# A change to a kernel

A Trainium2 kernel in raw Bass. Each change is traced through the code before it is run; then its result is given, and at the end why.

## The inputs

From the reference program:

~~~python
kernel_name = 'mk_hybrid_d1_jaxref_r8_7ec2b7'
~~~

The reference program's inputs, by name, type and shape:

~~~text
L0_attn_a_x: float32 [16, 512, 128]
L0_attn_a_W_qkv: float32 [384, 128]
L0_attn_a_b_qkv: float32 [384]
L0_attn_a_W_out: float32 [128, 128]
L0_attn_a_b_out: float32 [128]
L0_attn_a_W_gate: float32 [128, 128]
L0_attn_a_b_gate: float32 [128]
L0_attn_a_scale_gain: float32 [11, 16]
L0_attn_a_W_qscale: float32 [11, 8]
L0_attn_a_identity_bypass: float32 [16]
L0_attn_b_A: float32 [128, 128]
L0_attn_b_B: float32 [128, 128]
L0_attn_b_C: float32 [128, 128]
L0_attn_b_gamma: float32 [128]
L0_attn_b_beta: float32 [128]
L0_ffn_Wg: float32 [8, 128]
L0_ffn_W1: float32 [8, 128, 512]
L0_ffn_b1: float32 [8, 512]
L0_ffn_W2: float32 [8, 512, 128]
L0_ffn_b2: float32 [8, 128]
~~~

## The kernel

This version passes the check below. Parts that the changes do not touch are left out, as marked.

~~~python
from collections import namedtuple
from contextlib import ExitStack
import numpy as np
import concourse.bass as bass
from concourse import mybir
F32 = mybir.dt.float32
F32R = mybir.dt.float32r
I32 = mybir.dt.int32
ACT = mybir.ActivationFunctionType
ALU = mybir.AluOpType
X_AXIS = mybir.AxisListType.X
ds = bass.ds
P = 128
NB, NT, D, H, NS, NE, NH = 16, 512, 128, 16, 11, 8, 512
# ... lines 15 to 17 left out
CT = 32
CW = CT * NB
TPC = CW // P
CHUNKS = NT // CT
HC = NH // P
EPS = 1e-5
D4 = [0.4829629131445341, 0.8365163037378079, 0.2241438680420134, -0.1294095225512604]
PACK = 8
Job = namedtuple("Job", "units chunks tiles slots")
def job(first, second=()):
    units = [(0, c) for c in first] + [(1, c) for c in second]
    tiles = len(units) * TPC
    return Job(units, len(units), tiles, tiles + NE - 1)
JOB = [job(range(0, 4)), job(range(4, 7)), job(range(7, 10), range(0, 1)), job(range(10, 13), range(1, 2)),
       job(range(13, 15), range(2, 4)), job(range(15, 16), range(4, 6)), job((), range(6, 12)), job((), range(12, 16))]
JOBS = len(JOB)
CHUNKS_BEFORE = [sum(x.chunks for x in JOB[:n]) for n in range(JOBS + 1)]
TILES_BEFORE = [sum(x.tiles for x in JOB[:n]) for n in range(JOBS + 1)]
SLOTS_BEFORE = [sum(x.slots for x in JOB[:n]) for n in range(JOBS + 1)]
WORDS = [-(-x.slots // PACK) for x in JOB]
WORDS_BEFORE = [sum(WORDS[:n]) for n in range(JOBS + 1)]
PREPS, SLOTS = CHUNKS_BEFORE[JOBS], SLOTS_BEFORE[JOBS]
GT, ST = max(x.tiles for x in JOB), max(x.slots for x in JOB)
JOB_OF_PREP = [n for n, x in enumerate(JOB) for _ in range(x.chunks)]
JOB_OF_SLOT = [n for n, x in enumerate(JOB) for _ in range(x.slots)]
# ... lines 43 to 49 stand in the diff
SLOT_BANK = [4, 5, 2, 3]
WIDE_JOB = 4
WIDE = SLOTS_BEFORE[WIDE_JOB]
def place(s):
    if s < WIDE:
        return s % 2
    return [2, 3, WIDE % 2, 1 - WIDE % 2][(s - WIDE) % 4]
def parts(s):
    return HC if s >= WIDE else 2
def prior(s):
    return next((m for m in range(s - 1, max(s - 5, -1), -1) if place(m) == place(s)), -1)
def uses(s):
    return sum(1 for m in range(s + 1) if place(m) == place(s))
TOGETHER = 3
LIMIT_SCATTER, LIMIT_GATHER = 4, 3
POW = [1 << m for m in range(9)]
TRI = [3 << m for m in range(8)]
PAD = CW
RING = 13
NPROD, NTERM = 7, 4
Shift = namedtuple("Shift", "g m steps")
def active(i):
    last = CT * (i + 1) - 1
    g0 = [m for m in range(8) if POW[m] <= last]
    g1 = [m for m in range(8) if TRI[m] <= last]
    return g0, g1, POW[8] <= last
def products(i):
    g0, g1, g2 = active(i)
# ... lines 78 to 80 left out
def terms(i):
    g0, g1, g2 = active(i)
    out = [Shift(None, 0, 0)] + [Shift(0, m, POW[m]) for m in g0] + [Shift(1, m, TRI[m]) for m in g1[::-1]]
    return out + ([Shift(2, 0, POW[8])] if g2 else [])
def batches(i):
    g0, g1, g2 = active(i)
    out, at = [], 0
    for ms in (g0, g1):
        for odd in range(2):
            n = len([m for m in ms if m % 2 == odd])
            out.append(range(at, at + n))
            at += n
    return [x for x in out if len(x)]
def batch_of(i, j):
    return next(b for b, x in enumerate(batches(i)) if j in x)
def last_batch(i, g):
    return max(b for b, x in enumerate(batches(i)) if products(i)[x[0]].g == g)
def farthest(shifts):
    return next(j for j, s in enumerate(shifts) if s.steps == TRI[7])
def halves(i, g):
    n = len(active(i)[g])
    return [min(4, n)] + ([n - 4] if n > 4 else [])
def last_term(i, g=None):
    return max(j for j, s in enumerate(terms(i)) if g is None or s.g == g)
def window(i, steps):
    at = CW * i - NB * steps
    return PAD + (at - RING * CW if at >= (RING - 1) * CW and i >= RING else at)
# ... lines 108 to 121 stand in the diff
        before = i - 1
# ... lines 123 to 345 stand in the diff
    out, end = {}, 0.0
    reader = {b: None for b in (1, 2, 3, 4, 5, 6, 7)}
    for key in ORDER["PE"]:
# ... lines 349 to 355 stand in the diff
            out[key] = int((BEGIN[key] - best[0]) * FILL_SHARE / FILL_US), best[1], best[2]
        if what == "turn":
            reader.pop(SLOT_BANK[place(n)])
        elif what == "result" and k == parts(n) - 1:
            reader[SLOT_BANK[place(n)]] = "yadd", n, 0
        elif what == "rT":
            reader.pop(6 + n % 2)
        elif what == "ry":
            reader[6 + n % 2] = "rres", n, 0
        elif what == "qproj":
            reader[1] = "product", n, len(products(n)) - 1
        elif what == "reduce" and k == 0:
            reader.pop(2)
# ... lines 369 to 375 stand in the diff
    return PLACE[what, n, k] + 1
def taken_before(what, n, k=0):
    return TURN[what, n, k]
def in_turn(what, n, k=0):
    return TURN[what, n, k] + 1
C_ID, C_UP, C_SEL = 0, 128, 256
C_REV = C_SEL + 64
C_KT = C_REV + NE
C_SI = C_KT + GT
C_PW = C_SI + ST
C_KEPT = C_PW + ST
C_BLK = C_KEPT
C_HM = C_BLK + P
C_ESEL = C_HM + H
C_ALL = C_ESEL + 4 * P
def constants():
    c = np.zeros((P, C_ALL), np.float32)
    k = np.arange(P)
    c[:, C_ID:C_ID + P] = np.eye(P)
    c[:, C_UP:C_UP + P] = k[:, None] < k[None, :]
    c[:, C_BLK:C_BLK + P] = k[:, None] // HD == k[None, :] // HD
    for s in range(2):
# ... lines 398 to 406 left out
class Steps:
# ... lines 408 to 413 left out
    def wait(self, n=None):
        self.eng.wait_ge(self.sem, self.n if n is None else n)
def build(nc, a, consts, out):
    with ExitStack() as ctx:
# ... lines 418 to 424 left out
        K = sb("K", [P, PAD + RING * CW])
        V = sb("V", [P, PAD + RING * CW])
        cst = sb("cst", [P, C_KEPT])
        esel = sb("esel", [P, 4 * P], F32R)
        b1T = sb("b1T", [P, NE * HC])
# ... lines 430 to 456 left out
        term = [sb(f"term{j}", [P, CW]) for j in range(NTERM)]
        xn = term[3]
        made = sb("made", [P, NPROD * CW])
        prod = [made[:, j * CW:(j + 1) * CW] for j in range(NPROD)]
        w = TPC * H * NS
        gains, gmax, gsum = made[:, 0:w], made[:, w:w + TPC * H], made[:, w + TPC * H:w + 2 * TPC * H]
        w8 = made[:, w + 2 * TPC * H:w + 3 * TPC * H]
# ... lines 464 to 467 left out
        w2 = sb("w2", [P, NE * HC * D])
        xsb = [sb(f"xsb{u}", [P, P]) for u in range(X_RING)]
        xTb = [sb(f"xTb{u}", [P, P]) for u in range(2)]
        hT = [sb(f"hT{u}", [P, HC * P]) for u in range(2)]
# ... lines 472 to 493 left out
        late = PAD + 6 * CW
        wload, small, srows = V[:, late:late + 8 * D], V[:, late + 8 * D:late + 10 * D], V[0:NS, late + 10 * D:late + 11 * D]
        eload = V[:, late + 11 * D:late + 15 * D]
        bload = V[:, late + 15 * D:late + 16 * D + H]
# ... lines 498 to 510 left out
        S = {n: sem(n) for n in names}
        x_in = [sem(f"x_in{j}") for j in range(4)]
        xs_in = [sem(f"xs_in{u}") for u in range(X_RING)]
        w1_in = [sem(f"w1_in{u}") for u in range(W_RING)]
        w1_late_in = [sem(f"w1_late_in{u}") for u in range(LATE_RING)]
# ... lines 516 to 534 left out
        def first_matrix(n):
            late = n - SLOTS_BEFORE[LATE_JOB]
# ... lines 537 to 552 left out
        def _(sp):
# ... lines 554 to 571 left out
            for what, n, k in ORDER["SP"]:
                if what == "loadw":
                    late = n - SLOTS_BEFORE[LATE_JOB]
                    ring = LATE_RING if late >= 0 else W_RING
                    sp.wait_ge(S["tiles_ready"], JOB_OF_SLOT[n] + 1)
                    if late == 0:
                        sp.wait_ge(S["products_ready"], nth("product", CHUNKS - 1, len(products(CHUNKS - 1)) - 1))
                    elif n >= W_RING and not 0 < late < LATE_RING:
                        sp.wait_ge(S["hidden_ready"], nth("hidden", n - ring, parts(n - ring) - 1))
                    e = sp.value_load(te_i[:, n:n + 1], min_val=0, max_val=NE - 1)
                    buf, landed, _ = first_matrix(n)
                    sp.dma_start(buf, a["W1"][ds(e, 1), :, :].rearrange("a d h -> (a d) h")).then_inc(landed, 16)
                elif what == "loadx":
# ... lines 585 to 588 left out
                    if n >= X_RING:
                        sp.wait_ge(S["x_turned"], nth("turn", n - X_RING))
                    sp.dma_start(xsb[n % X_RING][:], xs[j % 2][s * P:(s + 1) * P, :]).then_inc(xs_in[n % X_RING], 16)
                elif what == "store":
                    j = JOB_OF_SLOT[n]
                    s = n - SLOTS_BEFORE[j]
                    sp.wait_ge(S["y_ready"], nth("yadd", n))
                    if j >= 2:
                        sp.wait_ge(S["y_added"], nth("gadd", CHUNKS_BEFORE[j - 1] - 1))
                    sp.dma_start(ys[j % 2][s * P:(s + 1) * P, :], ysb[place(n)][:]).then_inc(ys_out[place(n)], 16)
                elif what == "outst":
                    g = n * TPC + k
                    sp.wait_ge(S["y_added"], nth("gadd", PREP_OF[1, n]))
# ... lines 602 to 604 left out
        def _(pool):
# ... lines 606 to 633 left out
            for what, n, k in ORDER["POOL"]:
                if what == "xmom":
                    lo, hi = STATS_GROUP[n]
                    pool.wait_ge(S["x_stats"], nth("xstats", hi - 1))
                    moments(xraw[:, 0:(hi - lo) * TPC * 6], xrs[:, lo * TPC:hi * TPC], xnm[:, lo * TPC:hi * TPC],
                            (hi - lo) * TPC).then_inc(S["x_moments"], 1)
                elif what == "add":
                    pool.wait_ge(S["terms_ready"], nth("term", n, k))
                    if k > 1:
                        pool.wait_ge(S["terms_added"], nth("add", n, k - 1))
                    elif n:
                        pool.wait_ge(S["bank0_filled"], in_turn("out", n - 1))
                    nc.gpsimd.tensor_tensor(acc[:], acc[:] if k > 1 else term[0][:], term[k % NTERM][:],
                                            ALU.add).then_inc(S["terms_added"], 1)
                elif what == "gmul":
                    pool.wait_ge(S["sums_inverted"], nth("grecip", n))
# ... lines 650 to 652 left out
                elif what == "pmom":
                    pool.wait_ge(S["p_stats"], nth("pstats", n))
                    if n >= 2:
                        pool.wait_ge(S["p_xn"], nth("pnorm", n - 2, TPC - 1))
                    moments(praw[n % 2][:], prs[n % 2][:], pnm[n % 2][:], TPC).then_inc(S["p_moments"], 1)
                elif what == "scatter":
                    if k == 0:
                        pool.wait_ge(S["slots_ready"], n + 1)
                        if n >= 2:
                            pool.wait_ge(S["x_turned"], nth("turn", SLOTS_BEFORE[n - 1] - 1))
                        else:
                            pool.wait_ge(S["zeros_written"], 16 * 2 * -(-ST // 4))
                    if n >= LIMIT_SCATTER and k and k % TOGETHER == 0:
                        c, q = divmod(k - 1, TPC)
                        pool.wait_ge(scattered[n % 2][q], tiles_scattered(n) - 16 * (JOB[n].chunks - c - 1))
                    at = TILES_BEFORE[n] + k
                    nc.gpsimd.indirect_dma_start(
                        out=xs[n % 2][0:JOB[n].slots * P, :], out_offset=bass.IndirectOffsetOnAxis(ap=slot_i[:, at:at + 1], axis=0),
                        in_=tile(normalised(CHUNKS_BEFORE[n] + k // TPC), k % TPC), in_offset=None).then_inc(
                            scattered[n % 2][k % TPC], 16)
                elif what == "gather":
# ... lines 674 to 678 left out
                    if k % TPC == 0 and p >= 2:
                        pool.wait_ge(S["y_added"], nth("gadd", p - 2))
# ... lines 681 to 684 left out
                    at = TILES_BEFORE[n] + k
                    nc.gpsimd.indirect_dma_start(
                        out=tile(back[p % 2], k % TPC), out_offset=None, in_=ys[n % 2][0:JOB[n].slots * P, :],
                        in_offset=bass.IndirectOffsetOnAxis(ap=slot_i[:, at:at + 1], axis=0)).then_inc(
                            back_in[p % 2][k % TPC], 16)
                elif what == "rmom":
                    pool.wait_ge(S["r_stats"], nth("rstats", n))
                    if n >= 2:
                        pool.wait_ge(S["r_xn"], nth("rnorm", n - 2, TPC - 1))
                    moments(rraw[n % 2][:], rrs[n % 2][:], rnm[n % 2][:], TPC).then_inc(S["r_moments"], 1)
                elif what == "rmom2":
                    pool.wait_ge(S["r_stats2"], nth("rstats2", n))
                    if n >= 2:
                        pool.wait_ge(S["r_xn2"], nth("rnorm2", n - 2, TPC - 1))
                    moments(rraw2[n % 2][:], rrs2[n % 2][:], rnm2[n % 2][:], TPC).then_inc(S["r_moments2"], 1)
        @block.scalar
        def _(act):
# ... lines 702 to 731 left out
            for what, n, k in ORDER["ACT"]:
                if what == "xnorm":
                    if k == 0:
                        act.wait_ge(S["x_moments"], nth("xmom", GROUP_OF[n]))
                        if n:
                            act.wait_ge(S["bank0_filled"], in_turn("xT", n - 1))
                        if n >= 2:
                            act.wait_ge(S["terms_added"], nth("add", n - 2, last_term(n - 2)))
                    at = n * TPC + k
                    normalise(xn, chunk_x(n), xrs[:, at:at + 1], xnm[:, at:at + 1], k).then_inc(S["xn_ready"], 1)
                elif what == "xcopy":
                    act.wait_ge(S["bank0_filled"], in_turn("xT", n))
                    if n:
                        act.wait_ge(S["q_psum"], nth("qproj", n - 1))
                    nc.scalar.activation(xnT[:], bank[0][:], ACT.Copy).then_inc(S["bank0_taken"], 1)
                elif what in ("kcopy", "vcopy"):
                    j, buf, made_from = (1, K, "kproj") if what == "kcopy" else (2, V, "vproj")
                    act.wait_ge(S["bank0_filled"], in_turn(made_from, n))
                    if n >= RING:
                        if what == "kcopy":
                            act.wait_ge(S["products_ready"], nth("product", n - 1, farthest(products(n - 1))))
                        else:
                            act.wait_ge(S["terms_ready"], nth("term", n - 1, farthest(terms(n - 1))))
                    if n == 8:
                        act.wait_ge(S["zeros_written"], 16 * 2 * -(-ST // 4))
                    at = PAD + (n % RING) * CW
# ... lines 758 to 761 left out
                elif what == "exp":
                    act.wait_ge(S["bank0_taken"], in_turn("logit", n, 1))
                    nc.scalar.activation(gains, gains, ACT.Exp).then_inc(S["exp_done"], 1)
                elif what == "scale":
                    act.wait_ge(S["gains_ready"], nth("gmul", n))
# ... lines 767 to 773 left out
                elif what == "rcopy":
                    act.wait_ge(S["bank0_filled"], in_turn("rows", n, k))
                    if n and k < 2:
                        act.wait_ge(S["low_ready"], max(nth("low", n - 1, 2 * k + h) for h in range(len(halves(n - 1, k)))))
                    elif n and active(n - 1)[2]:
                        act.wait_ge(S["spread_ready"], nth("spread", n - 1, last_term(n - 1, 2)))
                    h = P if k < 2 else H
                    nc.scalar.activation(wt[k][0:h, :], bank[0][0:h, :], ACT.Copy).then_inc(S["bank0_taken"], 1)
                elif what == "high":
                    g, h = divmod(k, 2)
                    act.wait_ge(S["packed"], nth("pack", n, g))
                    if n:
                        act.wait_ge(S["spread_ready"], nth("spread", n - 1, last_term(n - 1, g)))
                    own = slice(64 * h, 64 * h + H * halves(n, g)[h])
                    nc.scalar.activation(spreads[g][h][own, :], wt[g][own, :], ACT.Copy).then_inc(S["high_ready"], 1)
                elif what == "tanh":
                    act.wait_ge(S["bank0_filled"], in_turn("gatep", n))
                    if n:
                        act.wait_ge(S["gated"], nth("gate", n - 1))
                    nc.scalar.activation(th[:], bank[0][:], ACT.Tanh, scale=0.5, bias=halfgb[:]).then_inc(S["bank0_taken"], 1)
                elif what == "pnorm":
                    if k == 0:
                        act.wait_ge(S["p_moments"], nth("pmom", n))
                        if n >= LATE:
                            act.wait_ge(S["terms_ready"], nth("term", CHUNKS - 1, last_term(CHUNKS - 1)))
# ... lines 799 to 805 left out
                elif what == "pcopy":
                    act.wait_ge(S["bank0_filled"], in_turn("pT", n))
                    nc.scalar.activation(pxT[:], bank[0][:], ACT.Copy).then_inc(S["bank0_taken"], 1)
                elif what == "turned":
                    act.wait_ge(S["x_turned"], nth("turn", n))
                    if prior(n) >= 0:
                        act.wait_ge(S["hidden_ready"], nth("hidden", prior(n), parts(prior(n)) - 1))
                    nc.scalar.activation(xTb[place(n)][:], bank[SLOT_BANK[place(n)]][:, 0:P], ACT.Copy).then_inc(S["x_turned_copy"], 1)
                elif what == "gelu":
# ... lines 815 to 818 left out
                    if k == 0:
                        bias[n] = held(act, expert(words[j], j, n) * HC, (NE - 1) * HC)
                        act.wait_ge(S["hidden_ready"], nth("hidden", n, parts(n) - 1))
# ... lines 822 to 851 left out
        def _(pe):
# ... lines 853 to 869 left out
            for what, n, k in ORDER["PE"]:
# ... lines 871 to 886 left out
                    nc.tensor.matmul(bank[0][:], tile(projT, j), xnT[:], start=True, stop=True).then_inc(S["bank0_filled"], 1)
# ... lines 888 to 1010 left out
                elif what == "step":
                    u = n % 2
                    if k:
                        pe.wait_ge(S["h_ready"], nth("state", n, k - 1))
                        prev = hid[u][:, (k - 1) * NB:k * NB]
                    else:
# ... lines 1017 to 1020 left out
                        prev = hid[1 - u][:, CW - NB:CW]
# ... lines 1022 to 1034 left out
        def _(dve):
# ... lines 1036 to 1093 left out
            for what, n, k in ORDER["DVE"]:
                if what == "xstats":
                    r = GROUP_OF[n]
                    at = (n - STATS_GROUP[r][0]) * TPC * 6
# ... lines 1098 to 1127 left out
                elif what == "product":
# ... lines 1129 to 1139 left out
                    at = window(n, products(n)[k].steps)
# ... lines 1141 to 1158 left out
                elif what == "term":
# ... lines 1160 to 1168 left out
                    at = window(n, terms(n)[k].steps)
# ... lines 1170 to 1229 left out
                    summed["ranks", n] = step.done(V_.tensor_tensor(bas[:], ctl[:], ntl[:], ALU.subtract))
# ... lines 1231 to 1296 left out
                elif what in ("rgam", "rbeta"):
# ... lines 1298 to 1302 left out
                    scale = tile(gbrow, j).unsqueeze(1).broadcast_to([P, TPC, D])
# ... lines 1304 to 1330 left out
~~~

## The check

Each version is built for the chip and then run in the instruction-level simulator with its race detector on. The run must end, and the outputs must be finite and agree with the reference within bounds. A version can fail by a data race, a semaphore race, a deadlock, NaN or inf, wrong values, a read of memory that it has not written, or a refusal by the build. The simulator fills memory that was never written with NaN and refuses most reads of bytes that still belong to an earlier tile.

## Change 1, to the kernel above

~~~diff
--- before.py
+++ after.py
@@ -43,7 +43,6 @@
 PASS_OF_PREP, CHUNK_OF_PREP = zip(*(u for x in JOB for u in x.units))
 PREP_OF = {u: p for p, u in enumerate(u for x in JOB for u in x.units)}
 W_RING, LATE_RING, X_RING, XN_RING = 3, 8, 4, 4
-PE_PACE = 0.93
 IDLE_US, FILL_US, FILL_SHARE, FREE_US = 0.5, 0.15, 0.65, 1.0
 LATE_JOB = 6
 LATE = CHUNKS_BEFORE[LATE_JOB]
@@ -108,14 +107,50 @@
 STATS_GROUP = [(0, 1), (1, 4), (4, 8), (8, 12), (12, 16)]
 GROUP_OF = [r for r, (lo, hi) in enumerate(STATS_GROUP) for _ in range(lo, hi)]
 LAST_READS = [("product", CHUNKS - 1, len(products(CHUNKS - 1)) - 1), ("term", CHUNKS - 1, last_term(CHUNKS - 1))]
-def timeline():
-    made, todo = {}, {}
-    def piece(engine, what, n, k, us, rank, after, lands=0.15, bank0=None):
-        us = us * PE_PACE if engine == "PE" else us
-        todo[what, n, k] = [engine, us, rank, [x for x in after if x is not None], lands, bank0]
+Piece = namedtuple("Piece", "engine pace took after bank0")
+PACE = dict(
+    counts=(0.45, 0.60), gatep=(0.87, 1.02), kproj=(0.87, 1.02), vproj=(0.87, 1.02), qproj=(0.87, 1.02), logit=(0.82, 0.97),
+    out=(1.33, 1.47), pT=(0.45, 0.60), plog=(0.87, 0.97), rT=(0.45, 0.60), reduce=(0.90, 1.04), reduce2=(0.87, 1.02),
+    rows=(0.42, 0.60), rxb=(0.93, 1.06), ry=(0.92, 1.06), step=(0.18, 0.25), turn=(0.12, 0.27), xT=(0.45, 0.60),
+    exp=(0.70, 0.79), high=(0.65, 0.63), kcopy=(0.58, 0.67), vcopy=(0.58, 0.67), pcopy=(0.49, 0.60), pnorm=(0.38, 0.48),
+    rnorm=(0.38, 0.48), rnorm2=(0.38, 0.48), xnorm=(0.38, 0.48), rcopy=(0.49, 0.58), rxcopy=(0.49, 0.60), state=(0.08, 0.18),
+    tanh=(0.58, 0.69), turned=(0.17, 0.28), xcopy=(0.49, 0.59), scale=(1.02, 1.10),
+    ccopy=(0.34, 0.38), choose=(1.45, 1.50), gadd=(0.61, 0.69), gate=(0.60, 0.68), grecip=(0.46, 0.54), gsum=(0.79, 0.87),
+    low=(0.71, 0.69), pack=(0.60, 0.68), pack2=(0.60, 0.68), plg=(0.12, 0.18), product=(0.66, 0.74), pstats=(0.78, 0.87),
+    ranks=(1.90, 2.00), rbeta=(0.60, 0.69), resid=(0.60, 0.68), rgam=(0.60, 0.69), rout=(0.60, 0.69), rres=(0.61, 0.69),
+    rstats=(0.78, 0.87), rstats2=(0.78, 0.87), shift=(0.99, 1.07), slots=(2.20, 2.20), texp=(4.00, 4.00), term=(0.605, 0.68),
+    wshift=(0.30, 0.36), xstats=(0.77, 0.86), yadd=(0.21, 0.28),
+    add=(1.42, 1.28), gather=(1.25, 0.95), gmul=(1.35, 1.40), pmom=(3.16, 3.17), rmom=(3.25, 3.25), rmom2=(3.25, 3.25),
+    scatter=(1.26, 0.97), xmom=(5.00, 5.10),
+    loadw=(1.10, 3.75), loadx=(0.45, 2.25), store=(0.45, 2.25), outst=(0.62, 2.60))
+HOP = {("ACT", "PE"): 0.13, ("ACT", "DVE"): 0.03, ("PE", "ACT"): 0.05, ("PE", "DVE"): 0.04, ("DVE", "PE"): 0.06, ("DVE", "ACT"): 0.03}
+HOP_OF = {("state", "step"): 0.05, ("step", "state"): 0.07, ("turned", "hidden"): 0.05, ("hidden", "gelu"): 0.13,
+          ("gelu", "result"): 0.13, ("result", "yadd"): 0.14, ("yadd", "turn"): 0.15, ("slots", "scatter"): 0.29}
+LANDS = {"scatter": 1.75, "gather": 1.70}
+BEGINS = {"PE": 23.5, "ACT": 23.5, "DVE": 22.5, "POOL": 12.0, "SP": 22.0}
+TABLE_US, TURN_US, LOOK_US, DAWDLE = 1.283, 0.11, 0.15, 50.0
+def cost(what, n, k):
+    if what in ("hidden", "result"):
+        us = 0.222 * HC / parts(n)
+        return us, us + 0.17
+    if what == "gelu":
+        us = 0.25 * HC / parts(n)
+        return us, us + 0.12
+    if what == "spread" and terms(n)[k].g not in (0, 1):
+        return 0.87, 1.02
+    if what == "spread":
+        return 0.31, 0.47
+    if what == "scale" and k == 2:
+        return 0.21, 0.31
+    if what == "xmom" and STATS_GROUP[n][1] - STATS_GROUP[n][0] == 1:
+        return 3.16, 3.17
+    return PACE[what]
+def pieces():
+    todo = {}
+    def piece(engine, what, n, k, after, bank0=None):
+        todo[what, n, k] = Piece(engine, *cost(what, n, k), [x for x in after if x is not None], bank0)
     def past(what, n, k=0):
         return (what, n, k) if n >= 0 else None
-    URGENT, USUAL = 0.0, 1.0
     for i in range(CHUNKS):
         prods, sums = products(i), terms(i)
         n = len(prods)
@@ -123,223 +158,221 @@
         prods_before = products(before) if i else []
         nb = len(prods_before)
         g0, g1, g2 = active(i)
-        piece("DVE", "xstats", i, 0, 1.13, USUAL, [past("xmom", GROUP_OF[i] - 1)])
+        piece("DVE", "xstats", i, 0, [past("xmom", GROUP_OF[i] - 1), past("xstats", i - 1)])
         for k in range(TPC):
-            piece("ACT", "xnorm", i, k, 0.29, USUAL,
-                  [("xmom", GROUP_OF[i], 0), past("xT", i - 1),
+            piece("ACT", "xnorm", i, k, [("xmom", GROUP_OF[i], 0), past("xT", i - 1), ("xnorm", i, k - 1) if k else None,
                    ("add", i - 2, last_term(i - 2)) if i >= 2 else None])
-        piece("PE", "xT", i, 0, 0.65, USUAL, [("xnorm", i, TPC - 1), past("qproj", i - 1), past("gatep", i - 1),
+        piece("PE", "xT", i, 0, [("xnorm", i, TPC - 1), past("vproj", i - 1), past("qproj", i - 1), past("gatep", i - 1),
                                              past("logit", i - 1, 1)], bank0=1)
-        piece("ACT", "xcopy", i, 0, 0.62, USUAL, [("xT", i, 0)], bank0=0)
-        piece("PE", "kproj", i, 0, 1.2, USUAL, [("xcopy", i, 0), ("product", before, farthest(prods_before)) if i >= RING else None],
+        piece("ACT", "xcopy", i, 0, [("xT", i, 0)], bank0=0)
+        piece("PE", "kproj", i, 0, [("xcopy", i, 0), ("product", before, farthest(prods_before)) if i >= RING else None],
               bank0=1)
-        piece("ACT", "kcopy", i, 0, 0.7, USUAL, [("kproj", i, 0)], bank0=0)
-        piece("PE", "vproj", i, 0, 1.2, USUAL, [("kproj", i, 0), ("term", before, farthest(terms(before))) if i >= RING else None],
+        piece("ACT", "kcopy", i, 0, [("kproj", i, 0)], bank0=0)
+        piece("PE", "vproj", i, 0, [("kproj", i, 0), ("term", before, farthest(terms(before))) if i >= RING else None],
               bank0=1)
-        piece("ACT", "vcopy", i, 0, 0.7, USUAL, [("vproj", i, 0)], bank0=0)
-        piece("PE", "qproj", i, 0, 1.1, USUAL, [("xcopy", i, 0), ("product", before, nb - 1) if i else None])
+        piece("ACT", "vcopy", i, 0, [("vproj", i, 0)], bank0=0)
+        piece("PE", "qproj", i, 0, [("xcopy", i, 0), ("product", before, nb - 1) if i else None])
         for h in range(2):
-            piece("PE", "logit", i, h, 1.3, USUAL,
-                  [("xcopy", i, 0), ("reduce", before, last_batch(before, 1)) if i else None, past("spread", before, 0),
+            piece("PE", "logit", i, h, [("xcopy", i, 0), ("reduce2", before, 0) if i and active(before)[2] else None, ("reduce", before, last_batch(before, 1)) if i else None, past("spread", before, 0),
                    ("logit", i, 0) if h else None, past("gmul", before)], bank0=1)
-            piece("DVE", "shift", i, h, 1.1, USUAL, [("logit", i, h)], bank0=0)
-        piece("ACT", "exp", i, 0, 3.3, USUAL, [("shift", i, 1)])
-        piece("DVE", "gsum", i, 0, 0.88, USUAL, [("exp", i, 0)])
-        piece("DVE", "grecip", i, 0, 0.55, USUAL, [("gsum", i, 0)])
-        piece("POOL", "gmul", i, 0, 1.8, USUAL, [("grecip", i, 0)])
+            piece("DVE", "shift", i, h, [("logit", i, h)], bank0=0)
+        piece("ACT", "exp", i, 0, [("shift", i, 1)])
+        piece("DVE", "gsum", i, 0, [("exp", i, 0)])
+        piece("DVE", "grecip", i, 0, [("gsum", i, 0)])
+        piece("POOL", "gmul", i, 0, [("grecip", i, 0)])
         for g in (0, 2, 1):
             if g < 2 or g2:
-                piece("ACT", "scale", i, g, 1.1 if g < 2 else 0.25, USUAL, [("gmul", i, 0)])
+                piece("ACT", "scale", i, g, [("gmul", i, 0)])
         for k in range(TPC):
-            piece("DVE", "wshift", i, k, 0.46, USUAL, [("scale", i, 0)])
+            piece("DVE", "wshift", i, k, [("scale", i, 0), ("wshift", i, k - 1) if k else None])
         if g2:
-            piece("DVE", "wshift", i, TPC, 0.32, USUAL, [("scale", i, 2)])
+            piece("DVE", "wshift", i, TPC, [("scale", i, 2), ("wshift", i, TPC - 1)])
         for g in (1, 0, 2):
             if g < 2 or g2:
                 free = [("low", before, 2 * g + h) for h in range(len(halves(before, g)))] if i and g < 2 else [] if g < 2 else \
                     [("spread", before, last_term(before, 2)) if i and active(before)[2] else None]
-                piece("PE", "rows", i, g, 0.8, USUAL,
-                      [("scale", i, 1) if g == 1 else ("wshift", i, TPC - 1 if g == 0 else TPC)] + free, bank0=1)
-                piece("ACT", "rcopy", i, g, 0.62, USUAL, [("rows", i, g)], bank0=0)
+                piece("PE", "rows", i, g, [("scale", i, 1) if g == 1 else ("wshift", i, TPC - 1 if g == 0 else TPC)] + free, bank0=1)
+                piece("ACT", "rcopy", i, g, [("rows", i, g)], bank0=0)
         for j, s in enumerate(prods):
             free = [("reduce", i, batch_of(i, j - NPROD))] if j >= NPROD else []
             if j < NPROD:
                 free = [("scale", i, 0), ("scale", i, 1), ("wshift", i, TPC - 1), ("rows", i, 0), ("rows", i, 1)]
                 if g2:
                     free += [("rows", i, 2)]
-            piece("DVE", "product", i, j, 0.76, USUAL,
-                  [("qproj", i, 0), ("kcopy", i, 0), ("product", i, j - 1) if j else None] + free)
+            piece("DVE", "product", i, j, [("qproj", i, 0), ("kcopy", i, 0), ("product", i, j - 1) if j else None] + free)
             if s.g == 2:
-                piece("PE", "reduce2", i, 0, 1.0, USUAL,
-                      [("product", i, j), ("reduce", i, last_batch(i, 1)), ("rcopy", i, 2)], bank0=1)
+                piece("PE", "reduce2", i, 0, [("product", i, j), ("reduce", i, last_batch(i, 1)), ("rcopy", i, 2)], bank0=1)
         for b, x in enumerate(batches(i)):
-            piece("PE", "reduce", i, b, [0, 0.85, 1.0, 1.15, 1.35][len(x)], USUAL,
-                  [("product", i, x[-1]), ("reduce", i, b - 1) if b else None,
+            piece("PE", "reduce", i, b, [("product", i, x[-1]), ("reduce", i, b - 1) if b else None,
                    ("term", before, last_term(before)) if i else None])
         for g in range(2):
-            piece("DVE", "pack", i, g, 0.7, USUAL, [("reduce", i, last_batch(i, g)), ("rcopy", i, g)])
+            piece("DVE", "pack", i, g, [("reduce", i, last_batch(i, g)), ("rcopy", i, g)])
             for h in range(len(halves(i, g))):
-                piece("ACT", "high", i, 2 * g + h, 0.62, USUAL,
-                      [("pack", i, g), ("spread", before, last_term(before, g)) if i else None])
-                piece("DVE", "low", i, 2 * g + h, 0.7, USUAL, [("high", i, 2 * g + h)])
+                piece("ACT", "high", i, 2 * g + h, [("pack", i, g), ("spread", before, last_term(before, g)) if i else None])
+                piece("DVE", "low", i, 2 * g + h, [("high", i, 2 * g + h)])
         if g2:
-            piece("DVE", "pack2", i, 0, 0.7, USUAL, [("reduce2", i, 0), ("rcopy", i, 2)], bank0=0)
+            piece("DVE", "pack2", i, 0, [("reduce2", i, 0), ("rcopy", i, 2)], bank0=0)
         for j, s in enumerate(sums):
             need = [("product", i, n - 1), ("pack", i, 0)] if j == 0 else \
                 [("low", i, 2 * s.g + s.m // 4)] if s.g < 2 else [("pack2", i, 0)]
-            piece("PE", "spread", i, j, 1.1 if j == 0 or s.g == 2 else 0.52, USUAL,
-                  need + [("pack", i, 1) if j == 1 else None, ("term", i, j - 2) if j >= 2 else None,
+            piece("PE", "spread", i, j, need + [("pack", i, 1) if j == 1 else None, ("term", i, j - 2) if j >= 2 else None,
                           ("spread", i, j - 1) if j else None])
-            piece("DVE", "term", i, j, 0.7, USUAL,
-                  [("spread", i, j), ("vcopy", i, 0), ("add", before, last_term(before)) if i else None,
+            piece("DVE", "term", i, j, [("term", i, j - 1) if j else None, ("spread", i, j), ("vcopy", i, 0), ("add", before, last_term(before)) if i else None,
                    ("xT", i + 1, 0) if j == 3 and i + 1 < CHUNKS else None,
                    ("add", i, max(1, j - NTERM)) if j >= NTERM else None])
             if j:
-                piece("POOL", "add", i, j, 1.36, USUAL,
-                      [("term", i, j), ("add", i, j - 1) if j > 1 else None, past("out", before)])
-        piece("PE", "gatep", i, 0, 1.2, USUAL, [("xcopy", i, 0), past("gate", before)], bank0=1)
-        piece("ACT", "tanh", i, 0, 0.65, USUAL, [("gatep", i, 0)], bank0=0)
-        piece("DVE", "gate", i, 0, 0.7, USUAL, [("add", i, n - 1), ("tanh", i, 0)])
-        piece("PE", "out", i, 0, 2.7, USUAL, [("gate", i, 0)], bank0=1)
-        piece("DVE", "resid", i, 0, 0.7, USUAL, [("out", i, 0)], bank0=0)
+                piece("POOL", "add", i, j, [("term", i, j), ("add", i, j - 1) if j > 1 else None, past("out", before)])
+        piece("PE", "gatep", i, 0, [("xcopy", i, 0), past("gate", before)], bank0=1)
+        piece("ACT", "tanh", i, 0, [("gatep", i, 0)], bank0=0)
+        piece("DVE", "gate", i, 0, [("add", i, n - 1), ("tanh", i, 0)])
+        piece("PE", "out", i, 0, [("gate", i, 0)], bank0=1)
+        piece("DVE", "resid", i, 0, [("out", i, 0)], bank0=0)
     for r, (lo, hi) in enumerate(STATS_GROUP):
-        piece("POOL", "xmom", r, 0, 3.2 if hi - lo == 1 else 5.5, USUAL, [("xstats", c, 0) for c in range(lo, hi)])
+        piece("POOL", "xmom", r, 0, [("xstats", c, 0) for c in range(lo, hi)])
     for p in range(PREPS):
         n, c = JOB_OF_PREP[p], CHUNK_OF_PREP[p]
-        rank = USUAL
-        piece("DVE", "pstats", p, 0, 1.13, rank, [("rout", c, 0) if PASS_OF_PREP[p] else ("resid", c, 0),
+        piece("DVE", "pstats", p, 0, [("rout", c, 0) if PASS_OF_PREP[p] else ("resid", c, 0),
                                                   past("pmom", p - 2), past("pstats", p - 1)])
-        piece("POOL", "pmom", p, 0, 3.2, rank, [("pstats", p, 0), past("pnorm", p - 2, TPC - 1)])
+        piece("POOL", "pmom", p, 0, [("pstats", p, 0), past("pnorm", p - 2, TPC - 1)])
         old = JOB_OF_PREP[p - XN_RING] if XN_RING <= p < LATE else None
         for k in range(TPC):
-            piece("ACT", "pnorm", p, k, 0.29, rank,
-                  [("pmom", p, 0)] + ([("scatter", old, JOB[old].tiles - 1)] if old is not None else [])
+            piece("ACT", "pnorm", p, k, [("pmom", p, 0), ("pnorm", p, k - 1) if k else None] + ([("scatter", old, JOB[old].tiles - 1)] if old is not None else [])
                   + (LAST_READS if p >= LATE else []))
-        piece("PE", "pT", p, 0, 0.65, rank, [("pnorm", p, TPC - 1), past("plog", p - 1)], bank0=1)
-        piece("ACT", "pcopy", p, 0, 0.62, rank, [("pT", p, 0)], bank0=0)
-        piece("PE", "plog", p, 0, 1.05, rank, [("pcopy", p, 0), past("slots", n - 1)], bank0=1)
-        piece("DVE", "plg", p, 0, 0.2, rank, [("plog", p, 0)], bank0=0)
+        piece("PE", "pT", p, 0, [("pnorm", p, TPC - 1), past("plog", p - 1)], bank0=1)
+        piece("ACT", "pcopy", p, 0, [("pT", p, 0)], bank0=0)
+        piece("PE", "plog", p, 0, [("pcopy", p, 0), past("slots", n - 1)], bank0=1)
+        piece("DVE", "plg", p, 0, [("plog", p, 0)], bank0=0)
     for n, x in enumerate(JOB):
-        rank = USUAL
         last = CHUNKS_BEFORE[n + 1] - 1
-        piece("DVE", "choose", n, 0, 2.0, rank, [("plg", last, 0), past("texp", n - 1)])
-        piece("PE", "counts", n, 0, 0.9, rank, [("choose", n, 0)], bank0=1)
-        piece("DVE", "ccopy", n, 0, 0.4, rank, [("counts", n, 0)], bank0=0)
-        piece("DVE", "ranks", n, 0, 3.0, rank, [("ccopy", n, 0)])
-        piece("DVE", "slots", n, 0, 2.2, rank, [("ranks", n, 0)])
-        piece("DVE", "texp", n, 0, 1.8, rank, [("slots", n, 0)])
+        piece("DVE", "choose", n, 0, [("plg", last, 0), past("texp", n - 1)])
+        piece("PE", "counts", n, 0, [("choose", n, 0)], bank0=1)
+        piece("DVE", "ccopy", n, 0, [("counts", n, 0)], bank0=0)
+        piece("DVE", "ranks", n, 0, [("ccopy", n, 0)])
+        piece("DVE", "slots", n, 0, [("ranks", n, 0)])
+        piece("DVE", "texp", n, 0, [("slots", n, 0)])
         for t in range(x.tiles):
-            piece("POOL", "scatter", n, t, 1.0, rank,
-                  [("slots", n, 0), ("scatter", n, t - 1) if t else past("scatter", n - 1, JOB[n - 1].tiles - 1),
-                   ("turn", SLOTS_BEFORE[n - 1] - 1, 0) if n >= 2 else None], lands=2.6)
+            piece("POOL", "scatter", n, t, [("slots", n, 0), ("scatter", n, t - 1) if t else past("scatter", n - 1, JOB[n - 1].tiles - 1),
+                   ("turn", SLOTS_BEFORE[n - 1] - 1, 0) if n >= 2 else None])
             q, k = divmod(t, TPC)
             p = CHUNKS_BEFORE[n] + q
-            piece("POOL", "gather", n, t, 1.0, rank,
-                  [("store", SLOTS_BEFORE[n + 1] - 1, 0), ("store", SLOTS_BEFORE[n + 1] - 2, 0), past("gadd", p - 2),
-                   ("gather", n, t - 1) if t else past("gather", n - 1, JOB[n - 1].tiles - 1)], lands=2.6)
+            piece("POOL", "gather", n, t, [("store", SLOTS_BEFORE[n + 1] - 1, 0), ("store", SLOTS_BEFORE[n + 1] - 2, 0), past("gadd", p - 2),
+                   ("gather", n, t - 1) if t else past("gather", n - 1, JOB[n - 1].tiles - 1)])
         for q in range(x.chunks):
             p = CHUNKS_BEFORE[n] + q
-            piece("DVE", "gadd", p, 0, 0.72, rank, [("gather", n, TPC * q + TPC - 1)])
+            piece("DVE", "gadd", p, 0, [("gather", n, TPC * q + TPC - 1)])
             if PASS_OF_PREP[p]:
                 for k in range(TPC):
-                    piece("SP", "outst", CHUNK_OF_PREP[p], k, 0.1, rank, [("gadd", p, 0)])
+                    piece("SP", "outst", CHUNK_OF_PREP[p], k, [("gadd", p, 0)])
     for s in range(SLOTS):
         n = JOB_OF_SLOT[s]
         x = JOB[n]
-        rank = USUAL
         prev = past("turn", s - 1)
         late = s - SLOTS_BEFORE[LATE_JOB]
         ring = LATE_RING if late >= 0 else W_RING
-        piece("SP", "loadw", s, 0, 0.3, rank,
-              [("texp", n, 0), past("loadw", s - 1)]
-              + ([LAST_READS[0]] if 0 <= late < LATE_RING else [past("hidden", s - ring, parts(s - ring) - 1)]), lands=3.2)
-        piece("SP", "loadx", s, 0, 0.15, rank, [("scatter", n, x.tiles - 1), past("turn", s - X_RING), past("loadx", s - 1)],
-              lands=2.6)
-        piece("PE", "turn", s, 0, 0.31, rank,
-              [("loadx", s, 0), past("yadd", prior(s)), prev] + ([LAST_READS[1]] if s == SLOTS_BEFORE[WIDE_JOB] else []))
-        piece("ACT", "turned", s, 0, 0.29, rank, [("turn", s, 0), past("hidden", prior(s), parts(prior(s)) - 1)])
+        piece("SP", "loadw", s, 0, [("texp", n, 0), past("loadw", s - 1)]
+              + ([LAST_READS[0]] if 0 <= late < LATE_RING else [past("hidden", s - ring, parts(s - ring) - 1)]))
+        piece("SP", "loadx", s, 0, [("scatter", n, x.tiles - 1), past("turn", s - X_RING), past("loadx", s - 1)])
+        piece("PE", "turn", s, 0, [("loadx", s, 0), past("yadd", prior(s)), prev] + ([LAST_READS[1]] if s == SLOTS_BEFORE[WIDE_JOB] else []))
+        piece("ACT", "turned", s, 0, [("turn", s, 0), past("hidden", prior(s), parts(prior(s)) - 1)])
         last = parts(s) - 1
         for h in range(last + 1):
-            piece("PE", "hidden", s, h, 1.32 / (last + 1), rank,
-                  [("turned", s, 0), ("loadw", s, 0), ("hidden", s, h - 1) if h else None])
-            piece("ACT", "gelu", s, h, 1.48 / (last + 1), rank,
-                  [("hidden", s, last), past("result", prior(s), parts(prior(s)) - 1), ("gelu", s, h - 1) if h else None])
-            piece("PE", "result", s, h, 1.36 / (last + 1), rank, [("gelu", s, last), ("result", s, h - 1) if h else None])
-        piece("DVE", "yadd", s, 0, 0.3, rank, [("result", s, last), past("store", prior(s))])
-        piece("SP", "store", s, 0, 0.15, rank, [("yadd", s, 0), past("store", s - 1),
-                                               ("gadd", CHUNKS_BEFORE[n - 1] - 1, 0) if n >= 2 else None], lands=2.6)
+            piece("PE", "hidden", s, h, [("turned", s, 0), ("loadw", s, 0), ("hidden", s, h - 1) if h else None])
+            piece("ACT", "gelu", s, h, [("hidden", s, last), past("result", prior(s), parts(prior(s)) - 1), ("gelu", s, h - 1) if h else None])
+            piece("PE", "result", s, h, [("gelu", s, last), ("result", s, h - 1) if h else None])
+        piece("DVE", "yadd", s, 0, [("result", s, last), past("store", prior(s))])
+        piece("SP", "store", s, 0, [("yadd", s, 0), past("store", s - 1),
+                                               ("gadd", CHUNKS_BEFORE[n - 1] - 1, 0) if n >= 2 else None])
     for c in range(CHUNKS):
-        piece("DVE", "rstats", c, 0, 1.13, USUAL, [("gadd", PREP_OF[0, c], 0), past("rmom", c - 2), past("rstats", c - 1)])
-        piece("POOL", "rmom", c, 0, 3.2, USUAL, [("rstats", c, 0), past("rnorm", c - 2, TPC - 1)])
+        piece("DVE", "rstats", c, 0, [("gadd", PREP_OF[0, c], 0), past("rmom", c - 2), past("rstats", c - 1)])
+        piece("POOL", "rmom", c, 0, [("rstats", c, 0), past("rnorm", c - 2, TPC - 1)])
         for k in range(TPC):
-            piece("ACT", "rnorm", c, k, 0.29, USUAL, [("rmom", c, 0), past("rout", c - 2)])
-        piece("PE", "rT", c, 0, 0.75, USUAL, [("rnorm", c, TPC - 1), past("rres", c - 2)])
-        piece("ACT", "rxcopy", c, 0, 0.62, USUAL, [("rT", c, 0), past("rxb", c - 1)])
-        piece("PE", "rxb", c, 0, 1.4, USUAL, [("rxcopy", c, 0)])
+            piece("ACT", "rnorm", c, k, [("rmom", c, 0), past("rout", c - 2), ("rnorm", c, k - 1) if k else None])
+        piece("PE", "rT", c, 0, [("rnorm", c, TPC - 1), past("rres", c - 2)])
+        piece("ACT", "rxcopy", c, 0, [("rT", c, 0), past("rxb", c - 1)])
+        piece("PE", "rxb", c, 0, [("rxcopy", c, 0)])
         for k in range(CT):
-            piece("PE", "step", c, k, 0.28, URGENT,
-                  [("state", c, k - 1) if k else past("state", c - 1, CT - 1), ("rxb", c, 0) if k == 0 else None])
-            piece("ACT", "state", c, k, 0.19, URGENT, [("step", c, k), past("ry", c - 2) if k == 0 else None])
-        piece("PE", "ry", c, 0, 1.35, USUAL, [("state", c, CT - 1)])
-        piece("DVE", "rres", c, 0, 0.7, USUAL, [("ry", c, 0)])
-        piece("DVE", "rstats2", c, 0, 1.13, USUAL, [("rres", c, 0), past("rmom2", c - 2)])
-        piece("POOL", "rmom2", c, 0, 3.2, USUAL, [("rstats2", c, 0), past("rnorm2", c - 2, TPC - 1)])
+            piece("PE", "step", c, k, [("state", c, k - 1) if k else past("state", c - 1, CT - 1), ("rxb", c, 0) if k == 0 else None])
+            piece("ACT", "state", c, k, [("step", c, k), past("ry", c - 2) if k == 0 else None])
+        piece("PE", "ry", c, 0, [("state", c, CT - 1)])
+        piece("DVE", "rres", c, 0, [("ry", c, 0)])
+        piece("DVE", "rstats2", c, 0, [("rres", c, 0), past("rmom2", c - 2)])
+        piece("POOL", "rmom2", c, 0, [("rstats2", c, 0), past("rnorm2", c - 2, TPC - 1)])
         for k in range(TPC):
-            piece("ACT", "rnorm2", c, k, 0.29, USUAL, [("rmom2", c, 0)])
-        piece("DVE", "rgam", c, 0, 0.72, USUAL, [("rnorm2", c, TPC - 1)])
-        piece("DVE", "rbeta", c, 0, 0.72, USUAL, [("rgam", c, 0)])
-        piece("DVE", "rout", c, 0, 0.72, USUAL, [("rbeta", c, 0)])
-    for key, x in todo.items():
-        for y in x[3]:
-            assert y in todo, (key, y)
-    engines = ["SP", "POOL", "ACT", "PE", "DVE"]
-    left = {key: len(x[3]) for key, x in todo.items()}
+            piece("ACT", "rnorm2", c, k, [("rmom2", c, 0), ("rnorm2", c, k - 1) if k else None])
+        piece("DVE", "rgam", c, 0, [("rnorm2", c, TPC - 1)])
+        piece("DVE", "rbeta", c, 0, [("rgam", c, 0)])
+        piece("DVE", "rout", c, 0, [("rbeta", c, 0)])
+    return todo
+def hop(todo, x, y):
+    e, f = todo[x].engine, todo[y].engine
+    return todo[x].took + HOP_OF.get((x[0], y[0]), HOP.get((e, f), 0.08)) + LANDS.get(x[0], 0.0)
+def timeline():
+    todo = pieces()
     followers = {key: [] for key in todo}
     for key, x in todo.items():
-        for y in x[3]:
+        for y in x.after:
+            assert y in todo, (key, y)
             followers[y].append(key)
-    can, free = {e: {} for e in engines}, {e: 0.0 for e in engines}
+    to_go, left = {}, {key: len(x) for key, x in followers.items()}
+    ends = [key for key, m in left.items() if m == 0]
+    while ends:
+        key = ends.pop()
+        to_go[key] = max((hop(todo, key, y) + to_go[y] for y in followers[key]), default=todo[key].took)
+        for y in todo[key].after:
+            left[y] -= 1
+            if left[y] == 0:
+                ends.append(y)
+    engines = ["PE", "ACT", "DVE", "POOL", "SP"]
+    left = {key: len(x.after) for key, x in todo.items()}
+    can, free = {e: {} for e in engines}, dict(BEGINS)
     order, begin = {e: [] for e in engines}, {}
     for key, m in left.items():
         if m == 0:
-            can[todo[key][0]][key] = 0.0
-    bank_free = 0.0
+            can[todo[key].engine][key] = 0.0
+    bank_free, gelus = 0.0, False
     while len(begin) < len(todo):
+        now, e = None, None
+        for f in engines:
+            ready = [max(r, bank_free) if todo[key].bank0 == 1 else r for key, r in can[f].items()
+                     if todo[key].bank0 != 1 or bank_free is not None]
+            if ready and (now is None or max(min(ready), free[f]) < now):
+                now, e = max(min(ready), free[f]), f
         best = None
-        for e in engines:
-            pick = None
-            for key, ready in can[e].items():
-                at = max(ready, free[e])
-                if todo[key][5] == 1:
-                    if bank_free is None:
-                        continue
-                    at = max(at, bank_free)
-                choice = (at, todo[key][2], ready, key)
-                if pick is None or choice[0] < pick[0] - 1e-9 or (abs(choice[0] - pick[0]) < 1e-9 and choice[1:3] < pick[1:3]):
-                    pick = choice
-            if pick is not None and (best is None or pick[0] < best[1][0]):
-                best = (e, pick)
-        assert best is not None, [k for k in todo if k not in begin][:10]
-        e, (at, _, _, key) = best
-        _, us, _, _, lands, bank0 = todo[key]
+        for key, r in can[e].items():
+            if todo[key].bank0 == 1:
+                if bank_free is None:
+                    continue
+                r = max(r, bank_free)
+            if r <= now + LOOK_US:
+                choice = (DAWDLE * max(0.0, r - now) - to_go[key], key)
+                if best is None or choice < best[0]:
+                    best = choice, max(r, now)
+        (_, key), at = best
+        what, n, k = key
+        if what in ("scatter", "gather") and n >= (LIMIT_SCATTER if what == "scatter" else LIMIT_GATHER) and k and k % TOGETHER == 0:
+            at = max(at, begin[what, n, k - 1] + todo[key].took + LANDS[what] + 0.3)
+        if what == "step" and order["PE"] and order["PE"][-1][0] != "step":
+            at = max(at, free["PE"] + TURN_US)
+        if what == "exp" and gelus or what == "gelu" and not gelus:
+            at, gelus = at + TABLE_US, not gelus
         del can[e][key]
-        begin[key], free[e] = at, at + us
+        begin[key], free[e] = at, at + todo[key].pace
         order[e].append(key)
-        if bank0 == 1:
+        if todo[key].bank0 == 1:
             bank_free = None
-        if bank0 == 0:
-            bank_free = at + us + lands
-        made[key] = at + us + lands
+        if todo[key].bank0 == 0:
+            bank_free = at + todo[key].took + HOP[e, "PE"]
         for y in followers[key]:
             left[y] -= 1
             if left[y] == 0:
-                can[todo[y][0]][y] = max(begin[z] + todo[z][1] if todo[z][0] == todo[y][0] else made[z] for z in todo[y][3])
+                f = todo[y].engine
+                can[f][y] = max(begin[z] + (todo[z].pace if todo[z].engine == f else hop(todo, z, y)) for z in todo[y].after)
     place, seen = {}, {}
     for key in (x for e in engines for x in order[e]):
-        if todo[key][5] is None:
+        if todo[key].bank0 is None:
             place[key] = seen.get(key[0], 0)
             seen[key[0]] = place[key] + 1
-    turn = {key: k for k, key in enumerate(key for key in order["PE"] if todo[key][5] == 1)}
+    turn = {key: k for k, key in enumerate(key for key in order["PE"] if todo[key].bank0 == 1)}
     return order, place, turn, begin, todo
 ORDER, PLACE, TURN, BEGIN, WORK = timeline()
 def fillings():
@@ -349,7 +382,7 @@
         what, n, k = key
         best = None
         for b, last in reader.items():
-            since = max(end, BEGIN[last] + WORK[last][1] + FREE_US) if last else end
+            since = max(end, BEGIN[last] + WORK[last].took + FREE_US) if last else end
             if best is None or since < best[0]:
                 best = since, b, last
         if best and end and BEGIN[key] - best[0] > IDLE_US:
@@ -369,7 +402,7 @@
             reader.pop(3)
         elif what == "spread" and k >= last_term(n) - 1:
             reader[2 + k % 2] = "term", n, k
-        end = BEGIN[key] + WORK[key][1]
+        end = BEGIN[key] + WORK[key].pace
     return out
 FILL = fillings()
 def nth(what, n, k=0):
~~~

### Trace

1. The diff by hunk.
 - Hunk 1 drops `PE_PACE`.
 - Hunk 2 adds `Piece`, `PACE`, `HOP`, `LANDS`, `BEGINS` and `cost`, and turns the start of `timeline` into `pieces`.
 - Hunk 3 strips times and ranks from every piece and adds edges: `xstats` to `xstats i-1`; `xnorm`, `pnorm`, `rnorm`, `rnorm2` and `wshift` to their k-1; `xT` to `vproj i-1`; `logit` to `reduce2`; `term` to `term j-1`. It then replaces the picker with one that ranks by longest remaining path `to_go`.
 - Hunks 4 and 5 rename tuple fields in `fillings`.
 - No buffer, bank, semaphore or emitted instruction changes by itself. What changes is the order in which each engine issues, hence `PLACE`, `TURN` and `FILL`.

2. Does the new Python run? `cost` must know every name. `hidden`, `result`, `gelu` and `spread` are handled by branches; the others, from `xstats` through `rout` and `outst`, each have a `PACE` entry. `HOP[e, "PE"]` is indexed only for pieces with `bank0=0`, which sit on ACT or DVE, and both keys exist. `rank` is gone with its uses. `(_, key), at = best` matches `best = choice, max(r, now)`. Among printed lines nothing else reads `PE_PACE`.

3. Could the added edges make a cycle? `logit i` waits for `reduce2 i-1`, which needs products and `rcopy` of i-1 only. `xT i` waits for `vproj i-1`, which needs `kproj i-1` and, from chunk 13 on, `term(i-2, farthest)`. `term(i-2, farthest)` needs `xT i-1` through j = 3, still earlier. `term(i,3)` needs `xT i+1`, which needs `logit i`, `qproj i` and `gatep i`; `gatep i` needs `gate i-1`. Indices fall at every turn, so the `to_go` walk ends.

4. Can the picked orders deadlock on the chip? Each piece enters `can` only after all of `after` has been placed, at a time no earlier than theirs. Engine times rise. A piece with `bank0 == 1` is excluded while `bank_free is None`, and its release restores it. The release of `reduce2` is `pack2`, which needs `rcopy(i,2)`; that is also a prerequisite of `reduce2`, so bank 0 is not held against it. Printed kernel waits were compared with edges: `xcopy` on `qproj n-1` (through `xT`), `rcopy` on `low n-1`, `high` on `spread n-1`, `tanh` on `gate n-1`, `scatter` on the last turn of job n-1, `store` on `gadd`. All are modelled.

5. A wait on `nth(x, last)` covers all of x only if `last` issues after the rest of x. Which groups depended on the old ready-time picking? `xnorm` k = 0..3 before `xT`: now chained. `xmom` waits `nth("xstats", hi - 1)`: chained, so for group (4,8) the stats of 4, 5, 6 precede 7. `pmom` waits on `nth("pnorm", n - 2, TPC - 1)`: chained within a chunk. `rcopy` takes a `max` over both `low` halves and needs no chain. `hidden`, `gelu`, `result`, `reduce`, `spread`, `add`, `turn`, `loadx`, `loadw`, `store`, `scatter` and `gather` already carry a predecessor edge.

6. One group has no chain: `gadd`. `store` of job j waits only for `nth("gadd", CHUNKS_BEFORE[j-1] - 1)`, the last of job j-2. If an earlier `gadd` of that job were issued later, could the store overwrite `ys` while a gather still reads? A swap needs both ready together. Gathers issue at 1.25 per tile, so chunks become ready about 5 µs apart, and DVE would have to pass over the first for that long. By the gather route `to_go` also favours the earlier: `gadd p` leads to `gather` of chunk p+2 and every gather after it, and one chunk is four tiles at about 2.73, roughly 11 more than `gadd p+1` has by that route. The store route of the last `gadd` comes close: job 5 has 19 slots at about 2.3, then four gathers and recurrence chunk 15. Against it, `gadd` of chunk 12 has sixteen gathers, four more and the same chunk. The sums are near. This stays the weakest place, improbable but not excluded.

7. Buffers freed by PE order. `xnT` is overwritten by `xcopy n` after `xT n`; its readers `kproj`, `vproj`, `qproj`, `gatep` and `logit` of n-1 must sit before `xT n`. `kproj` precedes `vproj`; the other four are listed in `xT`. `made` holds both products and `gains`: `logit i` leads to `shift`, which overwrites them. Readers are the reduces (last batch), `reduce2` (the new edge) and `spread(i-1,0)`. All precede `logit i` on PE, and matmuls complete in program order by the Trainium skill's TensorE page. The product and shift waits themselves are left out.

8. `term[3]` is `xn`. `xnorm n` waits `add(n-2, last)`; `term(n-1,3)` waits `xT n`. First trip: `xnorm 1`, `xT 1`, then `term(0,3)`. Middle: `term(7,3)` after `xT 8`, and `term(7,7)` later by the chain. Last: chunk 15 has no `xT 16` and the edge is omitted. No overlap opens.

9. Banks 2 and 3: `reduce(i,0)` needs `term(i-1, last)`, and the new `term j-1` edge puts `term(i-1, last-1)`, the other bank's reader, ahead of it on DVE. `turn` at `WIDE` carries `LAST_READS[1]`, and later turns follow through `prev`. Banks 4 and 5: `turn s` follows `yadd(prior(s))`. Banks 6 and 7: `rT c` follows `rres c-2`. The bank collision warned of in the PSUM page needs an overlap these edges exclude.

10. `fillings` pops without a default, so a double pop would be a KeyError. `reader.pop(2)` at `reduce(n,0)` is undone at the last two spreads, one of each parity. `turn` pops are undone at the last `result`; `rT` by `ry`. Each next pop follows its restore. A fill's reader begins and ends before `BEGIN[key]`, so a wait on it closes no cycle. Whether the fill waits is in lines left out.

11. DMA semaphores under a new order: two stores on one `ys_out[place]` cannot be in flight together, because the `store(prior(s))` edge to `yadd s` reflects `ysb` reuse (the DVE wait is left out). `xs_in` reuse waits `turn n-4`. `loadw` for 0 < late < 8 has no reuse wait, but is chained behind late 0, which has the product wait. For scatters at n ≥ 4, the awaited value counts tile k-1, the last issued on that semaphore, so no later increment can fill it.

12. Register words in `gelu` are read per job in partly hidden lines. `turn` is chained and the earlier slot has the longer `to_go`, so slots should stay in order.

13. Weighing: no certain fault appears. First among possible faults is a race on `ys` from reordered `gadd`, then an unseen order assumption. The riskiest new access is `shift` overwriting `made` after a moved `logit`, closed by the added `("reduce2", before, 0)` edge. The forecast is that the version passes.

Verdict before the run: it passes the check (chance of passing: 77 in 100).

### Result

The version passed the check. It also gave the right result on a Trainium2 chip.

## Why change 1 passed

A near version failed with a data race:

~~~text
RaceCondition: Single-core race (core 0)
READ(term0) without proper synchronization with prior op WRITE(term0) which is DVE instruction #392, but this READ is only synchronized with DVE instructions through #391.
Prior Instruction I-31757 : DVE TensorTensor wait:S[terms_added]>=59 out=[dt.float32@term0_set:[[512, 128], [1, 512]]] in=[dt.float32@bank2_set:[[512, 128], [1, 512]], dt.float32@V_set+3072:[[7168, 128], [1, 512]]] op=AluOpType.mult  update:S[terms_ready]++1
[cut]
~~~

From that version to this one:

~~~diff
--- before.py
+++ after.py
@@ -163,5 +163,5 @@
             piece("ACT", "xnorm", i, k, [("xmom", GROUP_OF[i], 0), past("xT", i - 1), ("xnorm", i, k - 1) if k else None,
                    ("add", i - 2, last_term(i - 2)) if i >= 2 else None])
-        piece("PE", "xT", i, 0, [("xnorm", i, TPC - 1), past("qproj", i - 1), past("gatep", i - 1),
+        piece("PE", "xT", i, 0, [("xnorm", i, TPC - 1), past("vproj", i - 1), past("qproj", i - 1), past("gatep", i - 1),
                                              past("logit", i - 1, 1)], bank0=1)
         piece("ACT", "xcopy", i, 0, [("xT", i, 0)], bank0=0)
@@ -174,5 +174,5 @@
         piece("PE", "qproj", i, 0, [("xcopy", i, 0), ("product", before, nb - 1) if i else None])
         for h in range(2):
-            piece("PE", "logit", i, h, [("xcopy", i, 0), ("reduce", before, last_batch(before, 1)) if i else None, past("spread", before, 0),
+            piece("PE", "logit", i, h, [("xcopy", i, 0), ("reduce2", before, 0) if i and active(before)[2] else None, ("reduce", before, last_batch(before, 1)) if i else None, past("spread", before, 0),
                    ("logit", i, 0) if h else None, past("gmul", before)], bank0=1)
             piece("DVE", "shift", i, h, [("logit", i, h)], bank0=0)
@@ -218,5 +218,5 @@
             piece("PE", "spread", i, j, need + [("pack", i, 1) if j == 1 else None, ("term", i, j - 2) if j >= 2 else None,
                           ("spread", i, j - 1) if j else None])
-            piece("DVE", "term", i, j, [("spread", i, j), ("vcopy", i, 0), ("add", before, last_term(before)) if i else None,
+            piece("DVE", "term", i, j, [("term", i, j - 1) if j else None, ("spread", i, j), ("vcopy", i, 0), ("add", before, last_term(before)) if i else None,
                    ("xT", i + 1, 0) if j == 3 and i + 1 < CHUNKS else None,
                    ("add", i, max(1, j - NTERM)) if j >= NTERM else None])
~~~

The `add` for k = 1 reads two buffers, `term[0][:]` and `term[k % NTERM][:]`, but waits for their writers only once: `pool.wait_ge(S["terms_ready"], nth("term", n, k))`. `nth` returns the piece's place in issue order plus one, so that count covers term 0 only if DVE issues term 0 before term 1. The new picker ranks by `to_go` and keeps no such order by itself. The edge `("term", i, j - 1) if j else None` supplies it.

The near version lacks this edge. Its message names an unsynchronised READ of `term0` after DVE write #392, with synchronisation only through #391. The write reads `bank2` and `V_set+3072`. Counted in elements, 3072 = 512 + 512·5, which is `window(5, 0)`. The wait `S[terms_added]>=59` agrees: chunks 0 to 4 have 9 + 11 + 12 + 13 + 14 = 59 adds. So #392 is term 0 of chunk 5. The reader is likely the k = 1 add of that chunk on Pool, and #391 likely term 1 issued first; the message names neither. `spread` permits the swap, because its `term` edge reaches back only to j - 2.

The rule comes from the code and the message: a counting wait covers a second operand whose writer counts on the same semaphore only if that operand's writer is earlier in the counted order.

The trace in hindsight. The forecast was right, but the deciding risk was not closed. Step 5 asks the right question, whether waits rely on issue order, yet never tests `term` against the two reads of the k = 1 `add`. Step 9 uses the `term j-1` edge only for PSUM banks, and step 13 calls the `logit` edge the riskiest place. Two statements are false, though neither changes the verdict. Step 4 puts the `scatter` wait on the last turn of job n-1, but `SLOTS_BEFORE[n - 1] - 1` is the last slot of job n-2. Step 3 says that `reduce2 i-1` needs only products and `rcopy` of i-1, but it also needs `("reduce", i, last_batch(i, 1))` of that chunk, which in turn needs the last term of the chunk before.

Step 6's `gadd` doubt rests on near-equal path sums. The pass found no such race in this order, and the chip gave the right result once. The code still has no `gadd` chain, so another set of paces is not run. Steps 7, 10, 11 and 12 lean partly on left-out lines.

To carry over. When a change reorders instructions whose semaphore targets are computed from issue order, list every operand each wait must cover, and check that a chain, or a `max` over the writers' places as the target, puts each operand's writer at or before the counted one.
